# A change to a kernel

A Trainium2 kernel in raw Bass. Each change is traced through the code before it is run; then its result is given, and at the end why.

## The inputs

From the reference program:

~~~python
kernel_name = 'mk_adaln_d1_jaxref_r4_58890e'
_drawn_inputs = setup_inputs
def setup_inputs(seed: int=0):
    np.random.seed(seed)
    _w = jnp.asarray
    def _L0_attn_setup():
        import jax, jax.numpy as jnp
        import numpy as np
        B, T, EMB, HEADS = (4, 512, 256, 16)
        CHUNK = EMB // HEADS
        key = jax.random.key(seed)
        kx, kq, kk, kv, ku = jax.random.split(key, 5)
        s = CHUNK ** (-0.5)
        return {'x': jax.random.normal(kx, (B, T, EMB), jnp.float32), 'Wq': jax.random.normal(kq, (CHUNK, CHUNK), jnp.float32) * s, 'Wk': jax.random.normal(kk, (CHUNK, CHUNK), jnp.float32) * s, 'Wv': jax.random.normal(kv, (CHUNK, CHUNK), jnp.float32) * s, 'Wu': jax.random.normal(ku, (EMB, EMB), jnp.float32) * EMB ** (-0.5), 'bu': jnp.zeros((EMB,), jnp.float32)}
    _L0_attn_in = _L0_attn_setup()
    def _L0_ffn_setup():
        import jax, jax.numpy as jnp
        import numpy as np
        E = 16
        K = 4
        NG = 4
        TG = 2
        SCALE = 2.5
        NORM_TOPK = True
        H = 256
        I = 128
        SH_I = I * 2
        B, S = (2, 512)
        key = jax.random.key(seed)
        ks = jax.random.split(key, 9)
        def w(k, shape, fan_in):
            return jax.random.normal(k, shape, jnp.float32) * (1.0 / np.sqrt(fan_in))
        return {'hidden_states': jax.random.normal(ks[0], (B, S, H), jnp.float32), 'gate_w': w(ks[1], (E, H), H), 'gate_bias': jnp.zeros((E,), jnp.float32), 'Wg': w(ks[2], (E, I, H), H), 'Wu': w(ks[3], (E, I, H), H), 'Wd': w(ks[4], (E, H, I), I), 'Ws_g': w(ks[5], (SH_I, H), H), 'Ws_u': w(ks[6], (SH_I, H), H), 'Ws_d': w(ks[7], (H, SH_I), SH_I)}
    _L0_ffn_in = _L0_ffn_setup()
    _L0_c = _w((lambda *s: np.random.randn(*s).astype(np.float32) * 0.05)(1, 256))
    _L0_wmod = _w((lambda *s: np.random.randn(*s).astype(np.float32) * 0.05)(256, 6 * 256) * 256 ** (-0.5))
    _d = {'L0_attn_x': _L0_attn_in['x'], 'L0_attn_Wq': _L0_attn_in['Wq'], 'L0_attn_Wk': _L0_attn_in['Wk'], 'L0_attn_Wv': _L0_attn_in['Wv'], 'L0_attn_Wu': _L0_attn_in['Wu'], 'L0_attn_bu': _L0_attn_in['bu'], 'L0_ffn_gate_w': _L0_ffn_in['gate_w'], 'L0_ffn_gate_bias': _L0_ffn_in['gate_bias'], 'L0_ffn_Wg': _L0_ffn_in['Wg'], 'L0_ffn_Wu': _L0_ffn_in['Wu'], 'L0_ffn_Wd': _L0_ffn_in['Wd'], 'L0_ffn_Ws_g': _L0_ffn_in['Ws_g'], 'L0_ffn_Ws_u': _L0_ffn_in['Ws_u'], 'L0_ffn_Ws_d': _L0_ffn_in['Ws_d'], 'L0_c': _L0_c, 'L0_wmod': _L0_wmod}
    _x0 = _d['L0_attn_x']
    _d['L0_attn_x'] = jax.random.normal(jax.random.fold_in(jax.random.key(seed), 1), (1, 4096, 256), dtype=_x0.dtype)
    del _x0
    return _d
def setup_inputs(seed=0):
    import zlib
    import numpy as np
    out = dict(_drawn_inputs(seed))
    spreads = {'L0_attn_bu': (0.0, 0.1), 'L0_ffn_gate_bias': (0.0, 0.1)}
    factors = {}
    for name, (base, spread) in spreads.items():
        noise = np.random.default_rng([zlib.crc32(name.encode()), seed]).standard_normal(out[name].shape)
        drawn = base * np.exp(spread * noise) if base else spread * noise
        out[name] = jnp.asarray(drawn.astype(out[name].dtype))
    for name, factor in factors.items():
        out[name] = (out[name] * factor).astype(out[name].dtype)
    return out
~~~

## The kernel

This version passes the check below. Parts that the changes do not touch are left out, as marked.

~~~python
import itertools
from contextlib import ExitStack
import concourse.bass as bass
from concourse import mybir
F32 = mybir.dt.float32
F32R = mybir.dt.float32r
BF16 = mybir.dt.bfloat16
I32 = mybir.dt.int32
ALU = mybir.AluOpType
ACT = mybir.ActivationFunctionType
AX_X = mybir.AxisListType.X
P = 128
T = 4096
D = 256
H = 16
C = D // H
NS = D // P
NT = T // P
BW = 512
NB = T // BW
TPB = BW // P
# ... lines 22 to 25 left out
HG = H // NG4
# ... lines 27 to 33 left out
TG = 2
RSCALE = 2.5
I = 128
SHARED = 2
U = SHARED + E
EARLY = 4
WU = 2 * NS * I + D
EPG = E // NG
XW = D + E + NG
NTILES = (T * TG + NG * (BW - 1)) // BW
FILLS = (NG * T + BW) // P
# ... lines 45 to 52 stand in the diff
def row_of_ones(eng, t, slot, g):
    row = RG * g + ROWS
    return eng.dma_start(t["K"][slot][row:row + 1, :, :].rearrange("a p (m n) -> a (p m) n", n=BW).bitcast(F32),
# ... lines 56 to 60 left out
def load_k_part(eng, t, d, G, ab, part, c0, c1, which):
    rows = d["ks"][part % 2, HG * C * G:HG * C * (G + 1), c0:c1]
    r0 = RG * ab + C * part
    eng.dma_start(t["K"][G % 2][r0:r0 + C, :, c0:c1].bitcast(F32),
                  rows.rearrange("(p g c) n -> g c p n", g=2, c=C)[ab]).then_inc(which, 16)
def load_q(eng, t, d, n):
    G, j = BLOCKS[n]
    for ab in range(2):
        for part in range(3):
            rows = d["qs"][part // 2, HG * C * G:HG * C * (G + 1), j * BW:(j + 1) * BW]
            r0 = RG * ab + C * part
            eng.dma_start(t["Q"][r0:r0 + C, n % QR, :, :].bitcast(F32),
                          rows.rearrange("(p g c) n -> g c p n", g=2, c=C)[ab]).then_inc(t["s_q"][n % QR], 16)
def stored(eng, t, c):
    eng.wait_ge(t["s_store"][c % 4], 16 * (c // 4 + 1))
def prepare(nc, t, d):
    with ExitStack() as ctx:
        def sb(name, shape, dt):
            return ctx.enter_context(nc.sbuf_tensor(name, shape, dt))
        def sem(name):
            return ctx.enter_context(nc.semaphore(name))
# ... lines 82 to 94 left out
        xn = sb("xn", [P, 2, TPB, D], F32)
        stats = sb("stats", [P, NT, 6], F32)
        mv = sb("mv", [P, NT, 2], F32)
        ve = sb("ve", [P, NT], F32)
        rstd = sb("rstd", [P, NT], F32)
# ... lines 100 to 105 left out
        tp = [ctx.enter_context(nc.psum_tensor(f"tp{i}", [P, BW], F32)) for i in range(2)]
# ... lines 107 to 116 left out
        s_grow, s_bc, s_ve, s_rstd, s_xn = sem("ga_row"), sem("ga_bcast"), sem("ve"), sem("rstd"), sem("xn")
        s_ones, s_wide = sem("ones_row"), sem("silu_c_wide")
        s_tp, s_hT, s_wbd = sem("transposed"), sem("hT_ready"), sem("wbd_ready")
# ... lines 120 to 123 left out
        with nc.Block() as block:
# ... lines 125 to 151 left out
            def _(pool):
# ... lines 153 to 168 left out
                def power(g):
                    pool.wait_ge(s_ve, g + 1)
                    c0, c1 = g * GT, (g + 1) * GT
                    pool.tensor_tensor(rstd[:, c0:c1], ve[:, c0:c1], half[:, c0:c1], ALU.pow).then_inc(s_rstd, 1)
                    pool.wait_ge(s_rstd, g + 1)
# ... lines 174 to 212 left out
                    yield dve.tensor_copy(t["modB"][:, 0, :], modr[:, 0:D])
                    yield dve.tensor_scalar(t["modB"][:, 1, :], modr[:, D:2 * D], 1.0, None, ALU.add)
# ... lines 215 to 365 left out
PAIRS = HG // 2
# ... lines 367 to 369 left out
S_RING = 2
# ... lines 371 to 380 left out
BLOCKS = [(G, j) for G in range(NG4) for j in (range(NB) if G % 2 == 0 else range(NB - 1, -1, -1))]
STEPS = [(G, j, k) for G, j in BLOCKS for k in key_order(j)]
# ... lines 383 to 388 left out
def halves(s):
    c0 = query_start(*STEPS[s][1:])
    return [(max(c0, h), h + BW // 2) for h in (0, BW // 2) if c0 < h + BW // 2]
PIECES_BEFORE = [sum(len(halves(i)) for i in range(s)) for s in range(len(STEPS) + 1)]
DIAGONALS_BEFORE = [sum(k >= TPB * j for G, j, k in STEPS[:s]) for s in range(len(STEPS) + 1)]
# ... lines 394 to 418 stand in the diff
            at += 5.5
            work += [(at, "RD", g)]
            work += [(at + 0.5 + 0.6 * i, "SC", divmod(i + TG * CHAINS[0][0], TG)) for i in range(TG * CHAINS[0][1])]
    return work
def attention_order():
    jobs = []
    for n, (G, j) in enumerate(BLOCKS):
        own = [(n, p, r, c, BW if c < j else (r + 1) * P) for r in range(TPB) for c in range(j + 1)
# ... lines 427 to 430 left out
    def target(now):
        for (s0, c0), (s1, c1) in zip(marks, marks[1:]):
            if now < s1:
                return c0 + (c1 - c0) * max(0.0, now - s0) / (s1 - s0)
        return marks[-1][1]
    pieces = [(s, h) for s in range(len(STEPS)) for h in range(len(halves(s)))]
    events, turned, closed, due = [], [], [], []
    ring, sent, asked, weighed = [0], [0], [0], [0]
# ... lines 439 to 445 left out
    def scores(now, most=len(jobs)):
# ... lines 447 to 459 left out
    def closing(now):
        before = len(events)
# ... lines 462 to 465 left out
        while closed and closed[0][0] <= now:
# ... lines 467 to 470 left out
            if G == NG4 - 1 and j >= NB - INSIDE:
                due.extend(follow_up(now, j))
                due.sort(key=lambda x: x[0])
        return 1 if len(events) > before and now >= FIRST[NB] else len(jobs)
# ... lines 475 to 480 stand in the diff
                ring[0] += 1
            taken = kind in ON_VECTOR
            events.append((kind, e))
        return taken and target(now) - sent[0] < BEHIND
# ... lines 485 to 500 left out
    for s, (G, j, k) in enumerate(STEPS):
# ... lines 502 to 522 left out
        for u, at in enumerate(LATE_AT):
# ... lines 524 to 529 left out
        for u, at in enumerate(cut_at, NX):
# ... lines 531 to 548 left out
        if not project(s + 1):
            scores(s + 1, most)
    weigh(len(STEPS), len(pieces))
# ... lines 552 to 558 stand in the diff
    with ExitStack() as ctx:
        def sb(name, shape, dt):
            return ctx.enter_context(nc.sbuf_tensor(name, shape, dt))
        def sem(name):
            return ctx.enter_context(nc.semaphore("at_" + name))
# ... lines 564 to 566 left out
        rt = t["routing"]
# ... lines 568 to 576 left out
        S = [ctx.enter_context(nc.psum_tensor(f"S{i}", [P, 2, BW], F32)) for i in range(S_RING)]
# ... lines 578 to 580 left out
        s_k = [None] + [sem(f"k{G}_in") for G in range(1, NG4)]
        s_q = t["s_q"]
        s_m = [sem(f"m_in{i}") for i in range(2)]
        s_ones, s_zero = t["s_ones"], sem("o_zero")
        s_full, s_free, s_nm = sem("s_full"), sem("s_free"), sem("nm_full")
        s_st, s_exp, s_pv, s_od, s_y = sem("st_full"), sem("exp_done"), sem("pv_done"), sem("od_done"), sem("y_chain")
        s_tri = sem("triangle_cleared")
        s_pad, s_pads = sem("pad_made"), sem("pads_out")
        s_wl, s_wp, s_ws = sem("w_in"), sem("w_parts"), sem("w_out")
# ... lines 590 to 592 left out
        for kind, e in events:
# ... lines 594 to 600 left out
            def need(name, which, value):
                if value > reached.get(name, 0):
                    reached[name] = value
                    eng.wait_ge(which, value)
# ... lines 605 to 607 left out
        with nc.Block() as block:
# ... lines 609 to 866 left out
            def _(dve):
# ... lines 868 to 871 left out
                for kind, e in events:
                    if kind == "S":
# ... lines 874 to 877 left out
                        a, step = TPB * p + r, PAIRS * TPB
# ... lines 879 to 893 left out
                    elif kind == "YO":
# ... lines 895 to 902 left out
                        dve.tensor_tensor(
# ... lines 904 to 906 left out
                            ALU.mult).then_inc(s_free, 1)
                    elif kind == "GS":
                        scale_wu(dve, t)
                    elif kind == "PT":
                        need("full", s_full, e[0] + 1)
                        dve.tensor_copy(t["yT"][:, :, :], S[e[0] % S_RING][:, :, :]).then_inc(s_free, 1)
                    elif kind == "PP":
                        need("full", s_full, e[0] + 1)
                        residual(dve, t, e[1], S[e[0] % S_RING]).then_inc(s_free, 1)
                    elif kind == "VA":
# ... lines 917 to 923 stand in the diff
                    elif kind == "PL":
                        slot_l, (b, i) = e
                        need("full", s_full, slot_l + 1)
                        dve.tensor_copy(rt["scores"][:, TPB * b + i:TPB * b + i + 2, :],
# ... lines 928 to 930 left out
                        if i:
                            dve.nop().then_inc(rt["s_lg"], 1)
                    elif kind == "RT":
                        g, times = e
                        if steps is None:
                            need("sig", rt["s_sig"], g + 1)
                            dve.wait_ge(rt["s_bias"], 16)
# ... lines 938 to 940 left out
                    elif kind == "CN":
# ... lines 942 to 944 left out
                        dve.tensor_copy(rt["counted"][:, 0:2 * CHAINS[g][1] * NG],
                                        S[slot_c % S_RING][:, 0, 0:2 * CHAINS[g][1] * NG]).then_inc(s_free, 1)
                        need("free", s_free, slot_c + 1)
                        steps = place_rows(dve, t, g, rt["counted"])
                    elif kind == "RD":
                        run_chain(dve, t, steps, 99)
                        steps, rt["open"] = None, []
                        dve.nop().then_inc(rt["s_rows"], 1)
def row_space(whole, nc, buf):
    at = [0]
# ... lines 955 to 958 left out
    def sem(name):
        return whole.enter_context(nc.semaphore(name))
# ... lines 961 to 963 left out
    yT, hn = (take(NS * BW).rearrange("p (s n) -> p s n", n=BW) for _ in range(2))
# ... lines 965 to 967 left out
    rows = take(NT * TG, I32).rearrange("p (n k) -> p n k", k=TG)
# ... lines 969 to 981 left out
    return dict(routing=r, yT=yT, hn=hn, wu=wu, token=token, rows=rows, tile_g=tile_g, tile_unit=tile_unit,
                tile_row=tile_row, tile_cw=tile_cw)
def routing_space(buf):
# ... lines 985 to 989 left out
    r, at = {}, 0
# ... lines 991 to 1005 left out
def place_in_order(b):
    return ROW_ORDER.index(b)
def x_of(t, b):
    return t["routing"]["x"][place_in_order(b) % XR]
def rows_of(t, b):
    return t["xe"][:, TPB * b:TPB * b + TPB, 0:D]
def linked(eng, t, name, ins):
    r = t["routing"]
    r["steps"][name] += 1
    ins.then_inc(r[name], 1)
    eng.wait_ge(r[name], r["steps"][name])
# ... lines 1017 to 1021 left out
def load_unit(sp, t, d, u):
    sp.dma_start(t["units"][:, u, :, :].rearrange("p a n -> p (a n)").bitcast(F32),
                 d["parts"][u].rearrange("p a n -> p (a n)")).then_inc(t["s_w"][0 if u < SHARED else 1], 16)
# ... lines 1025 to 1038 left out
    link(pool.tensor_copy(r["earlier"], r["every"]))
# ... lines 1040 to 1053 left out
def power(pool, t, b):
    r, o = t["routing"], place_in_order(b)
    pool.wait_ge(r["s_ve"], o + 1)
    pool.tensor_tensor(r["rstd"][:, o % 2, :], r["ve"][:, o % 2, :], r["half"], ALU.pow).then_inc(r["s_rstd"], 1)
# ... lines 1058 to 1066 left out
def scatter_tile(pool, t, d, n, k):
    pool.indirect_dma_start(d["lists"], bass.IndirectOffsetOnAxis(ap=t["rows"][:, n, k:k + 1], axis=0),
                            t["xe"][:, n, :], None).then_inc(t["s_sent"], 16)
def turn_rows(pe, t, rows, out):
    for s in range(NS):
        for i in range(TPB):
            ins = pe.transpose(out[:, s, i * P:(i + 1) * P], rows[:, i, s * P:(s + 1) * P], t["identf"][:, :])
    return ins
# ... lines 1075 to 1087 left out
def scale_wu(dve, t):
    r = t["routing"]
    dve.wait_ge(r["s_wu"], 16)
    for s in range(NS):
        dve.tensor_tensor(t["wu"][:, s, :], t["wu"][:, s, :], t["gab"][:, 0:D], ALU.mult).then_inc(r["s_wus"], 1)
def residual(dve, t, b, projected):
    dve.wait_ge(t["routing"]["s_xb"], place_in_order(b) + 1)
    x = x_of(t, b)
    return dve.tensor_tensor(x, x, projected[:, :, :].rearrange("p a (i n) -> p (a i) n", n=D), ALU.add)
def variance(dve, t, b, i):
    r, o = t["routing"], place_in_order(b) % 2
    for n in range(i, i + 2):
        ins = dve.bn_stats(r["stats"][:, o, n, :], x_of(t, b)[:, n, :])
    linked(dve, t, "s_norm", ins)
    if i:
        for n in range(TPB):
# ... lines 1104 to 1122 stand in the diff
    if step == 0:
        pool.wait_ge(r["s_rstd"], o + 1)
        for i in range(TPB):
            ins = pool.tensor_scalar(rows[:, i, :], x_of(t, b)[:, i, :], r["mv"][:, o % 2, i, 0:1],
                                     r["rstd"][:, o % 2, i:i + 1], ALU.subtract, ALU.mult)
        linked(pool, t, "s_pool", ins)
    elif step == 1:
        scale = t["modB"][:, 1, :].unsqueeze(1).broadcast_to([P, TPB, D])
        linked(pool, t, "s_pool", pool.tensor_tensor(rows, rows, scale, ALU.mult))
    else:
        shift = t["modB"][:, 0, :].unsqueeze(1).broadcast_to([P, TPB, D])
        pool.tensor_tensor(rows, rows, shift, ALU.add).then_inc(r["s_xn"], 1)
# ... lines 1135 to 1137 left out
def run_chain(dve, t, steps, times):
    for ins in itertools.islice(steps, times):
        if ins is None:
            return
        linked(dve, t, "s_route", ins)
def choose(dve, t, g, from_exp):
    r = t["routing"]
    t0, n = CHAINS[g]
    score, mask = chain_scores(t, g), r["chosen"][:, t0:t0 + n, :]
# ... lines 1147 to 1151 left out
        ins = dve.memset(grank[:, :, i:i + 1], float(NG - 1 - i))
# ... lines 1153 to 1170 left out
    dve.tensor_scalar(mask, grank, float(TG) - 0.5, None, ALU.is_lt).then_inc(r["s_mask"], 1)
# ... lines 1172 to 1176 left out
        ins = dve.max(top[:, i, :], sfc[:, i, :])
# ... lines 1178 to 1181 left out
        ins = dve.match_replace(left[:, i, :], top[:, i, :], sfc[:, i, :], MASKED)
# ... lines 1183 to 1190 left out
    xe = t["xe"][:, t0:t0 + n, :]
    dve.tensor_tensor(xe[:, :, D:D + E], score, wsum.unsqueeze(2).broadcast_to([P, n, E]), ALU.mult)
    yield dve.tensor_copy(xe[:, :, D + E:XW], t["token"][:, t0:t0 + n].unsqueeze(2).broadcast_to([P, n, XW - D - E]))
def count_places(pe, t, g, out):
    r = t["routing"]
    t0, n = CHAINS[g]
    pe.wait_ge(r["s_const"], 1)
    mask = r["chosen"][:, t0:t0 + n, :].rearrange("p t e -> p (t e)")
    pe.matmul(out[:, 0:n * NG], r["earlier"], mask, start=True, stop=True)
    return pe.matmul(out[:, n * NG:2 * n * NG], r["every"], mask, start=False, stop=True, skip_group_check=True)
def place_rows(dve, t, g, counted):
    r = t["routing"]
    t0, n = CHAINS[g]
    place, both, later, a, b = (r[k][:, 0:n] for k in ("place", "both", "later", "gs", "gtmp"))
    within, sums = (counted[:, i * n * NG:(i + 1) * n * NG].rearrange("p (t e) -> p t e", e=NG) for i in range(2))
    yield dve.tensor_copy(a, sums)
    step = 1
# ... lines 1208 to 1222 left out
    rows = t["rows"][:, t0:t0 + n, :]
    dve.tensor_copy(rows[:, :, 0], both)
    yield dve.tensor_copy(rows[:, :, 1], later)
def tile_table(dve, t):
    r = t["routing"]
    over, ntile, upto4, cum, past = (r[k] for k in ("over", "ntile", "upto4", "cum", "past"))
    count = r["carry"][:, 3, :]
# ... lines 1230 to 1243 left out
    yield dve.tensor_tensor(r["skip"], r["tile_no"], r["skip"], ALU.subtract)
    yield dve.tensor_scalar(r["row_f"], r["all_g"], float(T), None, ALU.mult)
    yield dve.scalar_tensor_tensor(out=r["row_f"], in0=r["skip"], scalar=float(BW), in1=r["row_f"],
# ... lines 1247 to 1253 stand in the diff
    for q, (kind, x) in enumerate(jobs):
        n = SHARED if kind == "S" else EPG
        items += [(q, k, k == n - 1) for k in range(n)]
# ... lines 1257 to 1268 stand in the diff
        uses += rest.get(it, [])
        if ("R", q + 1) in weighed_at and weighed_at["R", q + 1] == k:
# ... lines 1271 to 1277 stand in the diff
        def sem(name):
            return ctx.enter_context(nc.semaphore("ex_" + name))
        xe, rt = t["xe"], t["routing"]
        W = t["units"]
        ctx.enter_context(nc.sbuf_tensor("units_room", [P, U, 2, WU], F32R, side="right"))
        xs = sb("xs", [P, TPB, XW], F32)
        xb = xs[:, :, 0:D]
# ... lines 1285 to 1287 left out
        late = sb("late", [P, SPACE - 2 * TPB * D - 4 * WU], F32)
        hhi = sb("hhi", [P, 2, NS, BW], F32R)
        hlo = sb("hlo", [P, 2, NS, BW], F32R)
        sg = sb("sg", [P, 2, BW], F32)
# ... lines 1292 to 1296 left out
        idt = late[:, z0 + BW + 3 * NT + 4 * (NTILES + 1):][:, 0:4 * TPB].bitcast(I32).rearrange("p (a i) -> p a i", i=TPB)
        tp = ctx.enter_context(nc.psum_tensor("tpe", [P, NS, BW], F32))
        pair = [ctx.enter_context(nc.psum_tensor(f"gate_up{i}", [P, 2, BW], F32)) for i in range(2)]
# ... lines 1300 to 1307 stand in the diff
        s_tp, s_tpf, s_hi = sem("turned"), sem("turned_read"), sem("high")
# ... lines 1309 to 1314 stand in the diff
        def sent_upto(g):
            return 16 * TG * sum(n for t0, n in CHAINS[:g + 1])
        def needs(eng):
            reached = {}
            def need(name, which, value):
                if value > reached.get(name, 0):
                    reached[name] = value
                    eng.wait_ge(which, value)
            return need
        with nc.Block() as block:
# ... lines 1325 to 1339 stand in the diff
                        need("idt", s_idt, r)
                    row = sp.value_load(t["tile_row"][0:1, r:r + 1], min_val=0, max_val=NG * T)
                    sp.dma_start(xs[:, :, :], d["lists"][bass.ds(row, BW), :].rearrange("(i p) c -> p i c", p=P)
                                 ).then_inc(s_xs, 16)
                def weights(r):
                    need("tpf", s_tpf, use_of[("C", job_of[("R", r)])] + 1)
                    sp.dma_start(d["cwt"][E * r:E * r + E, :], zw[:, :]).then_inc(s_cws, 16)
# ... lines 1347 to 1354 left out
                def store(b):
                    need("took", s_took, job_of[("S", b)] + 1)
                    rows = x_of(t, b) if b in KEPT else rows_of(t, b)
# ... lines 1358 to 1386 stand in the diff
            @block.gpsimd
            def _(pool):
                need = needs(pool)
                def copy_up(m):
                    if m == 0:
                        need("w", t["s_w"][1], 16 * E)
# ... lines 1393 to 1398 stand in the diff
                    for part in range(2):
                        pool.tensor_copy(wup[:, m % 2, part, :],
                                         W[:, SHARED + m % EPG:U - EPG + m % EPG + 1, part, :][
# ... lines 1402 to 1412 left out
                def send(r, i):
# ... lines 1414 to 1416 left out
                    for b in own:
                        need(f"out{b}", s_out[b], 16)
                    pool.indirect_dma_start(d["out_rows"], bass.IndirectOffsetOnAxis(ap=idt[:, r % 4, i:i + 1], axis=0),
# ... lines 1420 to 1437 stand in the diff
                    for k in range(TG):
                        scatter_tile(pool, t, d, n, k)
                need("table", s_table, 1)
                units = {}
# ... lines 1442 to 1465 left out
            def _(pe):
                need = needs(pe)
                def turn(q):
# ... lines 1469 to 1474 left out
                    for half in range(NS):
                        for i in range(TPB):
                            rows = xe[:, TPB * x + i, :] if kind == "S" else xs[:, i, :]
# ... lines 1478 to 1508 left out
                def down(it):
                    q, k, last = items[it]
                    need("act", s_act, it + 1)
                    before, x = jobs[q - 1]
# ... lines 1513 to 1527 left out
                                            start=(k == 0 and m == 0 and i % 2 == 0), stop=(last and m == 2),
                                            skip_group_check=True)
                    ins.then_inc(s_d, 1)
# ... lines 1531 to 1540 stand in the diff
                        ins = count_places(pe, t, x, tp[:, 0, :])
                    ins.then_inc(s_tp, 1)
                need("w", t["s_w"][0], 16 * SHARED)
# ... lines 1544 to 1552 stand in the diff
                        down(it - 1)
                    if k == 0 and q + 1 < len(jobs):
# ... lines 1555 to 1561 left out
            def _(act):
                need = needs(act)
                def high(q):
                    if q >= 2:
                        need("u", s_u, ends[q - 2])
                    for half in range(NS):
                        need("tp", s_tp, written[("T", q)] - 1 + half)
                        act.activation(hhi[:, q % 2, half, :], tp[:, half, :], ACT.Copy).then_inc(s_hi, 1)
                def collect(q):
# ... lines 1571 to 1576 stand in the diff
                        need("sc", s_sc, 16 * TPB * (x - 1))
                    for i in range(0, TPB, 2):
                        act.activation(yo[:, x % 2, i:i + 2, :], ya[:, i:i + 2, :], ACT.Copy).then_inc(s_z, 1)
                def weights(q):
                    need("tp", s_tp, written[("C", q)])
                    need("cws", s_cws, 16 * jobs[q][1])
# ... lines 1583 to 1595 stand in the diff
                        if x == tail[1]:
                            need("tpf", s_tpf, use_of[use] + 1)
                            score = chain_scores(t, 2)
                            act.activation(score, score, ACT.Sigmoid).then_inc(rt["s_sig"], 1)
                high(0)
# ... lines 1601 to 1610 stand in the diff
                    need("pr", s_pr, it + 1)
                    act.activation(ahi[:, it % 2, :], sg[:, it % 2, :], ACT.Copy).then_inc(s_ahi, 1)
# ... lines 1613 to 1620 stand in the diff
                        weights(q + 1)
                collect(len(jobs) - 1)
            @block.vector
            def _(dve):
                need = needs(dve)
                def low(q):
                    if q >= 2:
                        need("u", s_u, ends[q - 2])
                    for half in range(NS):
                        need("hi", s_hi, NS * q + half + 1)
                        ins = dve.tensor_tensor(hlo[:, q % 2, half, :], tp[:, half, :], hhi[:, q % 2, half, :],
                                                ALU.subtract)
                    ins.then_inc(s_tpf, 1)
# ... lines 1634 to 1638 left out
                def take(q):
                    b = jobs[q][1]
                    need("d", s_d, ends[q])
                    if b in KEPT:
# ... lines 1643 to 1685 stand in the diff
                    need("u", s_u, it + 1)
                    up = hu[it % 2]
                    if kind == "R":
                        need(f"cwb{k}", s_cwb[k], 16 * (x + 1))
                        m = tile_items.index(it)
                        dve.tensor_tensor(up, up, cwb[:, k, :], ALU.mult).then_inc(s_cu, 1)
                        need("cu", s_cu, m + 1)
                    need("sg", s_sg, it + 1)
                    dve.tensor_tensor(sg[:, it % 2, :], sg[:, it % 2, :], up, ALU.mult).then_inc(s_pr, 1)
# ... lines 1695 to 1697 left out
                    dve.tensor_tensor(alo[:, it % 2, :], sg[:, it % 2, :], ahi[:, it % 2, :].bitcast(F32),
                                      ALU.subtract).then_inc(s_act, 1)
# ... lines 1700 to 1709 stand in the diff
    with ExitStack() as ctx:
        def sb(c, name, shape, dt):
            return c.enter_context(nc.sbuf_tensor(name, shape, dt))
# ... lines 1713 to 1718 left out
        with nc.sbuf_tensor("units", [P, U, 2, WU], F32R, side="right") as units:
# ... lines 1720 to 1727 left out
            t["modB"] = sb(mid, "modB", [P, 2, D], F32)
# ... lines 1729 to 1748 left out
def kernel(**inputs):
# ... lines 1750 to 1753 left out
    def units(w, s):
        both = _np.concatenate([s.reshape(2, I, D), w], axis=0)
# ... lines 1756 to 1770 left out
    d["x1"] = nc.dram_tensor("x1", [NB, P, TPB * D], F32).ap()
# ... lines 1772 to 1780 left out
~~~

## The check

Each version is built for the chip and then run in the instruction-level simulator with its race detector on. The run must end, and the outputs must be finite and agree with the reference within bounds. A version can fail by a data race, a semaphore race, a deadlock, NaN or inf, wrong values, a read of memory that it has not written, or a refusal by the build. The simulator fills memory that was never written with NaN and refuses most reads of bytes that still belong to an earlier tile.

## Change 1, to the kernel above

~~~diff
--- before.py
+++ after.py
@@ -45,8 +45,8 @@
 XR = 3
 ROW_ORDER = list(range(NB - 1, -1, -1))
 INSIDE = NB - 2
-CHAINS = ((5 * TPB, 3 * TPB), (2 * TPB, 3 * TPB), (0, 2 * TPB))
-CHAIN_OF = [2, 2, 1, 1, 1, 0, 0, 0]
+CHAINS = ((5 * TPB, 3 * TPB), (3 * TPB, 2 * TPB), (0, 3 * TPB))
+CHAIN_OF = [2, 2, 2, 1, 1, 0, 0, 0]
 CHAIN_BLOCKS = [[b for b in ROW_ORDER if CHAIN_OF[b] == g] for g in range(len(CHAINS))]
 KEPT = ROW_ORDER[-XR:]
 QT = 3 * TPB
@@ -394,25 +394,28 @@
 BEHIND = 1
 IN_RING = ("PT", "PP", "PX", "PL", "CN")
 ON_VECTOR = ("PT", "PP", "VA", "ND", "PX", "RT")
-SOON = [0, 0, 0.5, 5, 5, 5, 6, 6]
+SOON = [0, 0, 0.5, 4, 4, 5, 6, 6]
+ON_POOL = (4, 5, 6, 7)
 SPACE = 8064
 def follow_up(now, b):
     at = now + SOON[b]
     work = [(at, "PT", b), (at + 1.0, "PP", b), (at + 2.0, "VA", (b, 0)), (at + 3.0, "VA", (b, 2)), (at + 3.1, "PW", b)]
-    if b == CHAINS[1][0] // TPB:
-        work += [(at + 4.0, "ND", b)]
+    if b not in ON_POOL:
+        work += [(at + 4.0, "ND", (b, 0)), (at + 5.0, "ND", (b, 1))]
         at -= 2.5
     else:
         work += [(at + 4.0 + 1.2 * i, "NP", (b, i)) for i in range(3)]
-    work += [(at + 8.5, "PX", b), (at + 9.5, "PL", (b, 0)), (at + 10.5, "PL", (b, 2)), (at + 8.0, "PB", (b, 0)),
-             (at + 9.2, "PB", (b, 2))]
+    late = 99.0 if b in KEPT else 0.0
+    work += [(at + 8.0 + late, "PB", (b, 0)), (at + 9.2 + late, "PB", (b, 2))]
     if b not in KEPT:
-        work += [(at + 12.0, "XS", b), (at + 14.0, "XL", b - XR)]
+        work += [(at + 8.5, "PX", b), (at + 9.5, "PL", (b, 0)), (at + 10.5, "PL", (b, 2)),
+                 (at + 12.0, "XS", b), (at + 14.0, "XL", b - XR)]
         if b > XR:
             work += [(at + 16.0, "XB", b - XR)]
     g = CHAIN_OF[b]
-    if b == CHAINS[g][0] // TPB:
-        work += [(at + 11.0, "SG", g)] + [(at + 11.5 + i, "RT", (g, 3)) for i in range(12)]
+    if b == CHAINS[g][0] // TPB and g < 2:
+        apart = 1.0 if g == 0 else 0.5
+        work += [(at + 11.0, "SG", g)] + [(at + 11.5 + apart * i, "RT", (g, 3)) for i in range(12)]
         if g == 0:
             at += 23.5
             work += [(at, "CN", g)] + [(at + 0.5 + i, "RT", (g, 3)) for i in range(5)]
@@ -475,6 +478,8 @@
     def project(now):
         taken = False
         while due and due[0][0] <= now and not taken:
+            if due[0][1] in ON_VECTOR and target(now) - sent[0] >= 1.5 and now < len(STEPS):
+                break
             _, kind, e = due.pop(0)
             if kind in IN_RING:
                 e = (ring[0], e)
@@ -552,7 +557,7 @@
     closing(len(STEPS) + 9)
     due[:] = [x for x in due if x[1] != "RT"]
     while due:
-        project(len(STEPS) + 99)
+        project(len(STEPS) + 999)
     assert sent[0] == len(jobs) and not turned and not closed
     return events
 def attend(nc, t, d):
@@ -917,7 +922,7 @@
                         need("free", s_free, slot_of["PP", e[0]] + 1)
                         variance(dve, t, *e)
                     elif kind == "ND":
-                        normalise(dve, t, e)
+                        normalise(dve, t, *e)
                     elif kind == "PX":
                         need("full", s_full, e[0] + 1)
                         dve.tensor_copy(t["hn"][:, :, :], S[e[0] % S_RING][:, :, :]).then_inc(s_free, 1)
@@ -1104,19 +1109,21 @@
             ins = dve.bn_aggr(r["mv"][:, o, n, :], r["stats"][:, o, n, :])
         linked(dve, t, "s_norm", ins)
         dve.tensor_scalar(r["ve"][:, o, :], r["mv"][:, o, :, 1], EPS, None, ALU.add).then_inc(r["s_ve"], 1)
-def normalise(dve, t, b):
+def normalise(dve, t, b, shift):
     r, o = t["routing"], place_in_order(b)
-    dve.wait_ge(r["s_rstd"], o + 1)
     rows = rows_of(t, b)
-    for i in range(TPB):
-        ins = dve.scalar_tensor_tensor(out=rows[:, i, :], in0=x_of(t, b)[:, i, :],
-                                       scalar=r["mv"][:, o % 2, i, 0:1], in1=t["modB"][:, 1, :],
-                                       op0=ALU.subtract, op1=ALU.mult)
-    linked(dve, t, "s_norm", ins)
-    for i in range(TPB):
-        ins = dve.scalar_tensor_tensor(out=rows[:, i, :], in0=rows[:, i, :], scalar=r["rstd"][:, o % 2, i:i + 1],
-                                       in1=t["modB"][:, 0, :], op0=ALU.mult, op1=ALU.add)
-    ins.then_inc(r["s_xn"], 1)
+    if not shift:
+        dve.wait_ge(r["s_rstd"], o + 1)
+        for i in range(TPB):
+            ins = dve.scalar_tensor_tensor(out=rows[:, i, :], in0=x_of(t, b)[:, i, :],
+                                           scalar=r["mv"][:, o % 2, i, 0:1], in1=t["modB"][:, 1, :],
+                                           op0=ALU.subtract, op1=ALU.mult)
+        linked(dve, t, "s_norm", ins)
+    else:
+        for i in range(TPB):
+            ins = dve.scalar_tensor_tensor(out=rows[:, i, :], in0=rows[:, i, :], scalar=r["rstd"][:, o % 2, i:i + 1],
+                                           in1=t["modB"][:, 0, :], op0=ALU.mult, op1=ALU.add)
+        ins.then_inc(r["s_xn"], 1)
 def normalise_step(pool, t, b, step):
     r, o = t["routing"], place_in_order(b)
     rows = rows_of(t, b)
@@ -1247,7 +1254,7 @@
                                    op0=ALU.mult, op1=ALU.add)
     yield dve.tensor_scalar(t["tile_row"], r["row_f"], float(NG * T), None, ALU.min)
 def experts(nc, t, d):
-    own = [CHAINS[1][0] // TPB] + [b for b in ROW_ORDER if b != CHAINS[1][0] // TPB]
+    own = KEPT + ROW_ORDER[:-XR]
     jobs = [("S", b) for b in own] + [("R", r) for r in range(NTILES)]
     job_of = {job: q for q, job in enumerate(jobs)}
     items, ends = [], []
@@ -1257,12 +1264,11 @@
         ends.append(len(items))
     tile_items = [it for it, (q, k, last) in enumerate(items) if jobs[q][0] == "R"]
     reloaded = [b for b in own if b not in KEPT]
-    tail = [b for b in KEPT if b not in CHAIN_BLOCKS[1]]
+    tail = KEPT[1:]
     weighed_at = {("R", q + 1): 1 for q in range(len(jobs) - 1) if jobs[q + 1][0] == "R"}
-    rest = {0: [("N", 1)], 1: [("X", tail[0])], 2: [("L", tail[0])], 3: [("X", tail[1])], 4: [("L", tail[1])],
-            7: [("N", 2)]}
+    rest = {1: [("L", tail[0])], 3: [("L", tail[1])], 5: [("N", 2)]}
     finished_at = {use: it for it, some in rest.items() for use in some}
-    uses = [("T", 0)]
+    uses = [("T", 0), ("L", KEPT[0])]
     for it, (q, k, last) in enumerate(items):
         if k == 0 and q + 1 < len(jobs):
             uses.append(("T", q + 1))
@@ -1271,7 +1277,7 @@
             uses.append(("C", q + 1))
     use_of = {use: n for n, use in enumerate(uses)}
     written = {use: n + 1 + sum(x[0] == "T" for x in uses[:n + 1]) for n, use in enumerate(uses)}
-    chain_steps = 9
+    chain_steps = 12
     with ExitStack() as ctx:
         def sb(name, shape, dt):
             return ctx.enter_context(nc.sbuf_tensor(name, shape, dt))
@@ -1300,8 +1306,11 @@
         hg, hu = ([pair[i][:, w, :] for i in range(2)] for w in range(2))
         ya = ctx.enter_context(nc.psum_tensor("ya", [P, TPB, D], F32))
         ya2 = ya[:, :, :].rearrange("p (a i) n -> p a (i n)", a=2)
-        turned = [t["yT"], t["hn"]]
-        s_xs, s_xb, s_cws = sem("tile_in"), sem("base_in"), sem("cw_out")
+        turned = [t["yT"], sg[:, :, :]]
+        home = dict(zip(reloaded, (xb, x_of(t, tail[0]), x_of(t, tail[1]), x_of(t, tail[0]), x_of(t, tail[1]))))
+        before = {b: reloaded[i - 2] for i, b in enumerate(reloaded) if i >= 3}
+        s_xs, s_cws = sem("tile_in"), sem("cw_out")
+        s_xb = {b: sem(f"base_in{b}") for b in reloaded}
         s_cwb = [sem(f"cw_in{k}") for k in range(EPG)]
         s_sc, s_took = sem("rows_out"), sem("block_taken")
         s_out = [sem(f"block_out{b}") for b in range(NB)]
@@ -1309,6 +1318,7 @@
         s_u, s_d, s_sg, s_pr, s_ahi, s_act = sem("up"), sem("down"), sem("silu"), sem("product"), sem("act_high"), sem("act_low")
         s_cu, s_z, s_idt = sem("weighted_up"), sem("results_taken"), sem("tokens_taken")
         s_wu, s_wd = sem("up_copied"), sem("down_copied")
+        s_cn, s_cc, s_hn = sem("counted"), sem("counts_copied"), sem("rows_turned")
         s_yt, s_yc, s_pj, s_pd, s_table = sem("y_turned"), sem("y_copied"), sem("projected"), sem("added"), sem("table_ready")
         s_xn, s_base, s_rows = rt["s_xn"], rt["s_base"], rt["s_rows"]
         all_sent = 16 * TG * NT
@@ -1325,15 +1335,18 @@
             @block.sync
             def _(sp):
                 need = needs(sp)
-                def load_base(b):
-                    if b == reloaded[0]:
+                def load_base(i):
+                    b = reloaded[i]
+                    if i == 0:
                         need("xn", s_xn, NB)
+                    elif b in before:
+                        need("took", s_took, job_of[("S", before[b])] + 1)
                     else:
-                        need("took", s_took, job_of[("S", b)])
-                    sp.dma_start(xb, d["x1"][b].rearrange("p (i c) -> p i c", c=D)).then_inc(s_xb, 16)
+                        need(f"out{tail[i - 1]}", s_out[tail[i - 1]], 16)
+                    sp.dma_start(home[b], d["x1"][b].rearrange("p (i c) -> p i c", c=D)).then_inc(s_xb[b], 16)
                 def load_tile(r):
                     if r == 0:
-                        need("took", s_took, job_of[("S", reloaded[-1])] + 1)
+                        need("took", s_took, job_of[("S", reloaded[0])] + 1)
                         need("sent", t["s_sent"], all_sent)
                     else:
                         need("tp", s_tp, written[("C", job_of[("R", r - 1)])])
@@ -1358,29 +1371,29 @@
                     sp.dma_start(d["out"][TPB * b:TPB * b + TPB, :, :].rearrange("i p c -> p i c"),
                                  rows).then_inc(s_out[b], 16)
                 units = iter(range(EARLY, U))
-                for u in itertools.islice(units, 3):
-                    load_unit(sp, t, d, u)
-                load_base(reloaded[0])
-                for u in itertools.islice(units, 3):
-                    load_unit(sp, t, d, u)
-                for q, b in enumerate(own):
-                    if b == tail[0]:
+                def load_units(n):
+                    for u in itertools.islice(units, n):
+                        load_unit(sp, t, d, u)
+                load_units(3)
+                load_base(0)
+                load_units(2)
+                for i, b in enumerate(KEPT):
+                    store(b)
+                    load_units(2)
+                    if i:
+                        load_base(i)
+                for i, b in enumerate(reloaded[:-1]):
+                    if i == 3:
                         need("table", s_table, 1)
                         load_tile(0)
-                        break
                     store(b)
-                    if 0 < q < len(reloaded):
-                        load_base(reloaded[q])
-                    for u in itertools.islice(units, 2):
-                        load_unit(sp, t, d, u)
-                for u in units:
-                    load_unit(sp, t, d, u)
+                    load_units(2)
+                    if 0 < i < 3:
+                        load_base(i + 2)
                 for r in range(NTILES):
-                    if r == 0:
-                        store(tail[0])
                     weights(r)
                     if r == 0:
-                        store(tail[1])
+                        store(reloaded[-1])
                 need("sc", s_sc, 16 * TPB * NTILES)
                 for b in own:
                     need(f"out{b}", s_out[b], 16)
@@ -1393,6 +1406,7 @@
                         need("xbase", s_base, NB)
                         need("out", s_out[own[0]], 16)
                         need("tp", s_tp, written[("L", tail[1])])
+                        need("pj", s_pj, 2)
                     if m >= 2:
                         need("u", s_u, tile_items[m - 2] + 1)
                     unit = units[m // EPG]
@@ -1420,18 +1434,19 @@
                                             yo[:, r % 2, i, :], None, bounds_check=T - 1, oob_is_err=False,
                                             compute_op=ALU.add).then_inc(s_sc, 16)
                 biased(pool, t, tail[1])
-                for b in tail:
-                    power(pool, t, b)
-                    for step in range(3):
-                        normalise_step(pool, t, b, step)
                 need("rows", s_rows, 2)
                 need("sent", t["s_sent"], sent_upto(0))
-                for n in range(CHAINS[1][0], sum(CHAINS[1])):
-                    for k in range(TG):
+                second = itertools.product(range(CHAINS[1][0], sum(CHAINS[1])), range(TG))
+                for b in tail:
+                    for n, k in itertools.islice(second, 3):
                         scatter_tile(pool, t, d, n, k)
+                    power(pool, t, b)
                 need("pj", s_pj, 1)
                 for b, i in itertools.product(tail, (0, 2)):
                     base(pool, t, b, i, t["yT"][:, 0, :].rearrange("p (i n) -> p i n", n=D))
+                need("sg", s_sg, finished_at[("L", tail[1])] + 2)
+                for n, k in second:
+                    scatter_tile(pool, t, d, n, k)
                 need("rows", s_rows, 3)
                 need("sent", t["s_sent"], sent_upto(1))
                 for n in range(CHAINS[2][0], sum(CHAINS[2])):
@@ -1531,10 +1546,8 @@
                 def finish_row_block(use):
                     kind, x = use
                     need("tpf", s_tpf, use_of[use])
-                    if kind == "X":
-                        need("xn", s_xn, place_in_order(x) + 1)
-                        ins = turn_rows(pe, t, xe[:, TPB * x:TPB * x + TPB, :], tp)
-                    elif kind == "L":
+                    if kind == "L":
+                        need("hn", s_hn, KEPT.index(x) + 1)
                         ins = logits(pe, t, tp, range(TPB))
                     else:
                         need("mask", rt["s_mask"], x + 1)
@@ -1544,9 +1557,13 @@
                 turn(0)
                 for out, b in zip((ya2, pair[1]), tail):
                     turn_rows(pe, t, t["y"][:, TPB * b:TPB * b + TPB, :], out).then_inc(s_yt, 1)
+                need("mask", rt["s_mask"], 2)
+                count_places(pe, t, 1, pair[0][:, 0, :]).then_inc(s_cn, 1)
+                need("cc", s_cc, 1)
                 for i, out in enumerate((pair[0], ya2)):
                     need("yc", s_yc, i + 1)
                     project_rows(pe, t, out, turned[i]).then_inc(s_pj, 1)
+                finish_row_block(("L", KEPT[0]))
                 for it, (q, k, last) in enumerate(items):
                     up(it)
                     if it:
@@ -1571,6 +1588,7 @@
                     kind, x = jobs[q]
                     need("d", s_d, ends[q])
                     if x == 0:
+                        need("took", s_took, len(own))
                         for b in tail:
                             need(f"out{b}", s_out[b], 16)
                     if x >= 2:
@@ -1583,13 +1601,14 @@
                     if jobs[q][1] == 0:
                         need("pj", s_pj, 2)
                     act.activation(zw, tp[0:E, 0, :], ACT.Copy).then_inc(s_tpf, 1)
+                def keep_turned(q):
+                    if q:
+                        need("tp", s_tp, written[("L", KEPT[q - 1])])
+                    need("tp", s_tp, written[("T", q)])
+                    act.activation(t["hn"], tp[:, :, :], ACT.Copy).then_inc(s_hn, 1)
                 def finish_row_block(use):
                     kind, x = use
-                    if kind == "X":
-                        need("tp", s_tp, written[use])
-                        need("pj", s_pj, 2)
-                        act.activation(t["hn"], tp[:, :, :], ACT.Copy).then_inc(s_tpf, 1)
-                    elif kind == "L":
+                    if kind == "L":
                         need("tp", s_tp, written[use])
                         act.activation(rt["scores"][:, TPB * x:TPB * x + TPB, :], tp[:, 0, 0:TPB * E].rearrange(
                             "p (i n) -> p i n", n=E), ACT.Copy).then_inc(s_tpf, 1)
@@ -1601,10 +1620,13 @@
                 for i, out in enumerate((ya2, pair[1][:, :, :])):
                     need("yt", s_yt, i + 1)
                     act.activation(turned[i], out, ACT.Copy).then_inc(s_yc, 1)
-                high(1)
+                keep_turned(0)
+                finish_row_block(("L", KEPT[0]))
                 for it, (q, k, last) in enumerate(items):
                     need("u", s_u, it + 1)
                     need("act", s_act, it - 1)
+                    if it < 2:
+                        need("pj", s_pj, 2)
                     act.activation(sg[:, it % 2, :], hg[it % 2], ACT.Silu).then_inc(s_sg, 1)
                     if it >= 2:
                         need("d", s_d, it - 1)
@@ -1613,8 +1635,10 @@
                     if k == 0:
                         if q and jobs[q - 1][0] == "R":
                             collect(q - 1)
-                        if 0 < q < len(jobs) - 1:
+                        if q < len(jobs) - 1:
                             high(q + 1)
+                        if q + 1 < len(KEPT):
+                            keep_turned(q + 1)
                     for use in rest.get(it, []):
                         finish_row_block(use)
                     if weighed_at.get(("R", q + 1)) == k:
@@ -1643,43 +1667,44 @@
                         need("base", s_base, place_in_order(b) + 1)
                         ins = dve.tensor_tensor(x_of(t, b), x_of(t, b), ya[:, :, :], ALU.add)
                     else:
-                        need("xb", s_xb, 16 * (reloaded.index(b) + 1))
+                        need(f"xb{b}", s_xb[b], 16)
                         need("sent", t["s_sent"], sent_upto(CHAIN_OF[b]))
-                        ins = dve.tensor_tensor(rows_of(t, b), xb, ya[:, :, :], ALU.add)
+                        ins = dve.tensor_tensor(rows_of(t, b), home[b], ya[:, :, :], ALU.add)
                     ins.then_inc(s_took, 1)
                 def at_least(it):
                     while now[0] < it:
                         yield None
-                def placed(g):
-                    yield from at_least(finished_at[("N", g)])
-                    need("tp", s_tp, written[("N", g)])
+                def placed(g, which, count, counts):
+                    need(which, count, written.get(("N", g), 1))
                     n = 2 * CHAINS[g][1] * NG
-                    yield dve.tensor_copy(rt["counted"][:, 0:n], tp[:, 0, 0:n])
-                    dve.nop().then_inc(s_tpf, 1)
+                    yield dve.tensor_copy(rt["counted"][:, 0:n], counts[:, 0:n])
+                    dve.nop().then_inc(s_cc if g == 1 else s_tpf, 1)
                     yield from place_rows(dve, t, g, rt["counted"])
                     dve.nop().then_inc(s_rows, 1)
-                def last_chain():
+                def second_chain():
                     need("sig", rt["s_sig"], 2)
                     for steps in rt["open"] or [choose(dve, t, 1, True)]:
                         yield from steps
-                    yield from placed(1)
+                def last_chain():
                     yield from at_least(finished_at[("L", tail[1])])
                     need("sig", rt["s_sig"], 3)
                     yield from choose(dve, t, 2, False)
-                    yield from placed(2)
+                    yield from at_least(finished_at[("N", 2)])
+                    yield from placed(2, "tp", s_tp, tp[:, 0, :])
                     yield from tile_table(dve, t)
                     dve.nop().then_inc(s_table, 1)
                 chain, now = last_chain(), [-1]
-                run_chain(dve, t, chain, 8)
+                run_chain(dve, t, second_chain(), 99)
                 low(0)
-                run_chain(dve, t, chain, 12)
+                run_chain(dve, t, placed(1, "cn", s_cn, pair[0][:, 0, :]), 99)
                 for i, (b, out) in enumerate(zip(tail, (pair[0], ya2))):
                     need("pj", s_pj, i + 1)
                     residual(dve, t, b, out).then_inc(s_pd, 1)
                     need("pd", s_pd, i + 1)
                     for n in (0, 2):
                         variance(dve, t, b, n)
-                low(1)
+                for shift in range(2):
+                    normalise(dve, t, tail[0], shift)
                 for it, (q, k, last) in enumerate(items):
                     kind, x = jobs[q]
                     now[0] = it
@@ -1700,10 +1725,13 @@
                     if k == 0:
                         if q and jobs[q - 1][0] == "S":
                             take(q - 1)
-                        if 0 < q < len(jobs) - 1:
+                        if q < len(jobs) - 1:
                             low(q + 1)
                             if jobs[q + 1][0] == "R":
                                 tokens(jobs[q + 1][1])
+                    if it == 0:
+                        for shift in range(2):
+                            normalise(dve, t, tail[1], shift)
                     if kind == "S":
                         run_chain(dve, t, chain, 99 if it == len(own) * SHARED - 1 else chain_steps)
 def build(nc, d):
~~~

### Trace

1. Hunks in order.
- `CHAINS`/`CHAIN_OF`: chain 1 is tiles 12..19 (blocks 3, 4), chain 2 is tiles 0..11 (blocks 0, 1, 2).
- `follow_up`: new `SOON`, `ON_POOL`, two-part ND, no PX/PL for kept blocks, late PB, SG/RT only for g < 2.
- `project`: stops on vector work when behind; the final drain uses +999.
- `normalise` is split by `shift`.
- `experts`: `own`, `tail`, `rest`, `uses`, `chain_steps` 12.
- `turned[1]` moves to `sg`; `home`, `before`, five `s_xb`; new `s_cn`, `s_cc`, `s_hn`.
- SP: base loads, stores and units are reordered.
- Pool: `pj` wait in `copy_up`; tail normalisation leaves Pool; scatters are split.
- PE: use X is gone; chain 1 counts go to `pair[0]`; L of block 2 comes before the items.
- ACT: `keep_turned`, a `took` wait, a `pj` wait.
- DVE: `take` from `home`, split chains, tail normalisation.

2. Constants: `ROW_ORDER` = 7..0 and `KEPT` = [2,1,0], so `own` = [2,1,0,7,6,5,4,3], `tail` = [1,0], `reloaded` = [7,6,5,4,3]. Largest chain is 12 tiles in both versions, so the largest `counted[:, 0:2 * CHAINS[g][1] * NG]` does not grow. Chains still cover tiles 0..31 once.

3. Schedule in attention. `follow_up` runs for j >= 2. Block 2 issues PT, PP, VA, PW, ND, PB. Can chain 1's RT start before chain 0's RD? Block 5 closes at t; its RD is about t+5+23.5+5.5 = t+34. Block 3 closes near t+36 and its RT begins near t+48. `due` is sorted and popped from the head, and the new break holds the head, so delay does not swap them. Leftover RT is dropped, and `second_chain` continues `rt["open"]`. Late PB items carry +99, and +999 drains them; the break needs `now < len(STEPS)`, so the drain terminates.

4. Tile `tp`. `uses` = T0, L2, T1 (it 0), L1 (it 1), T2 (it 2), L0 (it 3), T3 (it 4), N2 (it 5). `written`: T0 2, L2 3, T1 5, L1 6, T2 8, L0 9, T3 11, N2 12. `keep_turned` reads `tp` but increments no `s_tpf`; can the next use overwrite it? T0, T1 and T2 are each followed by an L, which has `need("hn", s_hn, KEPT.index(x) + 1)`. Overwriting is held by that line and by `need("tpf", s_tpf, use_of[use])`. `hn` itself is rewritten only after `need("tp", s_tp, written[("L", KEPT[q - 1])])`.

5. `sg` as `turned[1]`. ACT copies `pair[1]` to `sg`, yc reaches 2, PE projects from `sg`, pj reaches 2. The first silu write is preceded by `if it < 2: need("pj", s_pj, 2)`. DVE's product waits on `s_sg`. Its shape [P,2,BW] matches [P,NS,BW], and it is F32.

6. `pair[0]`. PE counts chain 1 there after mask 2; DVE copies under `s_cn` 1 with a linked step, then a nop increments `s_cc`. The Trainium skill warns that a trailing nop is no completion signal by itself. Here `linked` has already waited for the yielded copy on DVE before the nop, so the copy is complete. `need("cc", s_cc, 1)` precedes `project_rows` into the same banks. PE also needs `yc` 1, which ACT gives without DVE. Waits for `pd` before up(0) are in omitted lines that the diff does not alter, and these banks already had that use.

7. Startup cycle? DVE finishes `second_chain` (mask 2), then low(0), then placed(1), giving rows 2. Pool takes rows 2, issues three scatters, and `power(1)` waits for ve 7. DVE's residual waits for pj 1, which PE gives after cc and yc. DVE variance gives ve 7 and 8, and Pool gives rstd 7 and 8. DVE's normalise of block 1 comes before the items; block 0's is at it 0. PE turn(1) at it 0 wants block 1; turn(2) at it 2 wants block 0. No edge returns.

8. Was the removed X wait the only order between normalised rows and PE? X had `need("xn", ...)`. Now T1 and T2 are first readers of rows written by DVE in this block. The head of `turn` is omitted, so its wait is unprinted. Nothing printed shows it missing; this remains a risk.

9. Chain 2 progress. At it 3, DVE waits for sig 3, given by ACT after L0; L0 needs hn 3 and low(2), both from it 2. PE's N2 at it 5 waits for mask 3. DVE gives 12 steps each at it 3, 4 and 5, or 36, equal to the 12 RT x 3 budget and to the previous 4 x 9. DVE at it 5 needs u 6 and d 4 from PE, which PE gave earlier, and sg 6 and ahi 6 from ACT. `choose` reaches mask before its final steps. `placed(2)` then waits for tp 12, supplied by PE.

10. Pool later. `need("sg", s_sg, 5)` needs silu of it 4. Before it, take(0) needs base 6, from attention's late PB, and take(1) at it 4 needs base 7; both tail bases are issued before the sg wait. take(6) for block 4 needs sent_upto(1) = 640, whose last scatters Pool issues after that sg wait. No cycle.

11. Base against normalise. Old Pool normalised the tail itself and then ran `base`. Now DVE reads `x_of(t, b)` while Pool may reach `base` after only pj 1 and rstd. Does `base` wait for xn? Its body is omitted. Block 2 already used DVE ND followed by Pool PB, so some wait was required either in `base` or in the PB handler. Which one is not printed.

12. Homes: 7 in `xb`; 6 and 4 in block 1's x; 5 and 3 in block 0's x. load_base(1) waits for out1, load_base(2) for out0, load_base(3) for took of 6 and load_base(4) for took of 5. Each reader waits on its own `s_xb[b]` at 16. load_tile(0) overwrites `xs` after took of block 7, value 4. All base loads precede the SP table wait, so take of 3 is not stuck. ACT's collect(R0) waits took 8 before `yo`; take of block 3 occurs at R0's first item, earlier than collect.

13. SP units: 14 remain after EARLY; 3+2+6 = 11, then 2, then 1. All 16 experts load before table. Stores cover all eight blocks, with 3 after weights(0). Weights(0) needs the C use at R0, one job after block 3's last items; take of 3 does not need its store. No cycle.

14. `low(1)`/`high(1)` move into it 0 (`if q < len(jobs) - 1`). PE up(2) at it 2 needs them; both come at it 0. mv and rstd slots are o%2 = 0 and 1 for blocks 1 and 0, with block 2's slot already consumed on DVE. `s_norm` steps stay in DVE order.

15. Weighing. Printed counts, homes and chain waits close. The riskiest new access is DVE's `normalise` of the tail rows and x: its PE reader depends on an omitted head of `turn`, and Pool's `base` on an omitted wait. Neither is shown missing. The riskiest printed one, `hn`, closes on `need("hn", s_hn, KEPT.index(x) + 1)`. A pass is forecast, with a data race on the tail's x next.

Verdict before the run: it passes the check (chance of passing: 70 in 100).

### Result

The version failed with a data race.

~~~text
PsumBankConflict: PSUM bank conflict (core 0): Activation READ(tpe) and the earlier DVE READ(tpe) both use PSUM bank 0, partitions 0-31, and nothing orders them: the earlier instruction is DVE instruction #1654 and engine Activation is only synchronized with DVE instructions through #1653.
Prior Instruction I-31264 : DVE TensorTensor wait:S[ex_high]>=1 out=[dt.float32r@hlo_set:[[2048, 128], [1, 512]]] in=[dt.float32@tpe_set:[[1024, 128], [1, 512]], dt.float32r@hhi_set:[[2048, 128], [1, 512]]] op=AluOpType.subtract 
Current Instruction I-30481 : ACT Activation out=[dt.float32@row_space_set+4096:[[8064, 128], [1, 1024]]] in=[dt.float32@tpe_set:[[1024, 128], [1, 1024]], 0, 1, 0] func=ActivationFunctionType.Copy  update:S[ex_rows_turned]++1
~~~

## Trying a fix

The message sets the Activation copy of `tpe` that raises `ex_rows_turned` against DVE instruction #1654, the subtract that waits `ex_high` >= 1. The first is `keep_turned(0)`, which the change added; the second is half 0 of `low(0)`, reading bank 0. `high(0)` brings `s_hi` to 1 and 2. That admits DVE, but gives ACT nothing back. `keep_turned` then waits only for PE through `s_tp` and reads both banks, while `low(0)` may still read them. Two readers on different engines also collide in a PSUM bank, as the Trainium skill's PSUM page states. `keep_turned(1)` and `keep_turned(2)` have the same gap. ACT needs the end of `low(q)`: `s_tpf` at `use_of[("T", q)] + 1`, hence 1, 3 and 5. Waiting inside `keep_turned` covers all three calls.

~~~diff
--- before.py
+++ after.py
@@ -1606,4 +1606,5 @@
                         need("tp", s_tp, written[("L", KEPT[q - 1])])
                     need("tp", s_tp, written[("T", q)])
+                    need("tpf", s_tpf, use_of[("T", q)] + 1)
                     act.activation(t["hn"], tp[:, :, :], ACT.Copy).then_inc(s_hn, 1)
                 def finish_row_block(use):
~~~

Each `low(q)` raises `s_tpf` after its last `tp` read, so all three copies follow both subtracts. `low(0)` needs only `high(0)`; `low(1)` and `low(2)` need `s_ahi` and `s_hi`, which ACT gives before `keep_turned`. `take(0)`, ahead of `low(2)`, needs PE's `s_d` and an earlier Pool base, so no cycle appears. The counts 1, 3 and 5 match the uses. The main remaining risk is a hidden race between DVE's tail `normalise` and Pool's `base`, whose waits are omitted. Chance of passing: 70 in 100.

The patched version passed the check.

The run confirms that with ACT held until `low(q)` has finished, the check passes; the patched version was not run on a chip. The patch cures the fault. The new wait gives up the overlap of DVE's subtractions with ACT's copy, which the bank rule forbids, and keeps the whole change. The reverse order, DVE's reads after ACT's copy, would also keep the two readers apart. The feared race between `normalise` and `base` did not show.

## Why change 1 failed

The deciding rule comes from the message and the Trainium skill's PSUM page: two engines may not access one bank and quadrant at once, reads against reads included. Before the change, ACT's copy of `tp` into `t["hn"]` ran on its own use, X, on which `low` did not run.

A chip can be harmed too: that page measures ScalarE-read with VectorE-read as `PSUM_COLLISION`, mostly with wrong data. Whether the two meet in time in this kernel is not run.

The trace in hindsight. Step 4 went wrong. It noted that "`keep_turned` reads `tp` but increments no `s_tpf`" and then asked only "can the next use overwrite it?". The `s_hn` wait on PE answers that, but a second reader was never considered. Placing the new ACT line and its waits beside `low` and its waits would have shown two engines on the same bank with no order between them.

Step 15 repeated the error by declaring `hn` closed and ranking the tail's x as the next danger. The doubts of steps 8 and 11, about the tail rows and x, concern code that the patched version keeps unchanged, and it passed the check. Step 14 followed the move of `low(1)` and `high(1)` to item 0 and checked only PE's need for them, not the `keep_turned(q + 1)` placed right after `high(q + 1)`. Step 13 has a slip without effect on the result: `weighed_at` puts the C use for R0 at `k == 1` of block 3's own job, item 15, and not one job after it.

To carry over. When a change adds another engine's read of a PSUM tile that is already being read, check that the two readers are ordered against each other by bank and quadrant, besides checking that the next write waits for both.
